# A change to a kernel

A Trainium2 kernel in raw Bass for eight cores. Each change is traced through the code before it is run; then its result is given, and at the end why.

## The inputs

From the reference program:

~~~python
kernel_name = 'mk_seq_postln_d1_jaxref_1024_b21275'
def setup_inputs(seed: int = 0):
    np.random.seed(seed)
    _w = jnp.asarray
    def _L0_attn_setup():
        import jax, jax.numpy as jnp
        import numpy as np
        B, S, D, K = (4, 4096, 1024, 64)
        key = jax.random.key(seed)
        kx, kq, kk, kv, ko = jax.random.split(key, 5)
        scale = 1.0 / np.sqrt(D)
        return {'x': jax.random.normal(kx, (B, S, D), dtype=jnp.float32), 'Wq': jax.random.uniform(kq, (K, D), dtype=jnp.float32, minval=-scale, maxval=scale), 'Wk': jax.random.uniform(kk, (K, D), dtype=jnp.float32, minval=-scale, maxval=scale), 'Wv': jax.random.uniform(kv, (K, D), dtype=jnp.float32, minval=-scale, maxval=scale), 'Wo': jax.random.uniform(ko, (D, K), dtype=jnp.float32, minval=-1.0 / np.sqrt(K), maxval=1.0 / np.sqrt(K))}
    _L0_attn_in = _L0_attn_setup()
    def _L0_ffn_setup():
        import jax, jax.numpy as jnp
        import numpy as np
        B, S, H, E, K, F = (4, 2048, 1024, 8, 512, 4096)
        key = jax.random.key(seed)
        k0, k1, k2, k3 = jax.random.split(key, 4)
        sc = lambda d: 1.0 / np.sqrt(d).astype(np.float32)
        return {'x': jax.random.normal(k0, (B, S, H), jnp.float32), 'Wg': jax.random.normal(k1, (E, H), jnp.float32) * sc(H), 'W1': jax.random.normal(k2, (E, H, F), jnp.float32) * sc(H), 'b1': jnp.zeros((E, F), jnp.float32), 'W2': jax.random.normal(k3, (E, F, H), jnp.float32) * sc(F), 'b2': jnp.zeros((E, H), jnp.float32)}
    _L0_ffn_in = _L0_ffn_setup()
    _d = {
        "L0_attn_x": _L0_attn_in["x"],
        "L0_attn_Wq": _L0_attn_in["Wq"],
        "L0_attn_Wk": _L0_attn_in["Wk"],
        "L0_attn_Wv": _L0_attn_in["Wv"],
        "L0_attn_Wo": _L0_attn_in["Wo"],
        "L0_ffn_Wg": _L0_ffn_in["Wg"],
        "L0_ffn_W1": _L0_ffn_in["W1"],
        "L0_ffn_b1": _L0_ffn_in["b1"],
        "L0_ffn_W2": _L0_ffn_in["W2"],
        "L0_ffn_b2": _L0_ffn_in["b2"],
    }
    _x0 = _d["L0_attn_x"]
    _d["L0_attn_x"] = jax.random.normal(jax.random.fold_in(jax.random.key(seed), 1), (8, 2048, 1024), dtype=_x0.dtype)
    del _x0
    return _d
~~~

## The kernel

This version passes the check below. Parts that the changes do not touch are left out, as marked.

~~~python
import numpy as np
import ml_dtypes
import concourse.bass as bass
import concourse.mybir as mybir
from concourse.bass_utils import run_bass_kernel_spmd
from contextlib import ExitStack
F32 = mybir.dt.float32
BF16 = mybir.dt.bfloat16
I32 = mybir.dt.int32
AF = mybir.ActivationFunctionType
ALU = mybir.AluOpType
IOA = bass.IndirectOffsetOnAxis
AX = mybir.AxisListType.X
S = 2048
D = 1024
HT = 8
E = 8
F = 4096
FT = 32
QD = 64
KSEL = 512
NCH = S // 128
NG = 4
NS = KSEL // 128
EPS = 1e-5
ROUNDS = 10
ROUNDS0 = 6
RING = 14
NPC = 16
T_FFN = FT + 2 * (3 + NS)
V_FFN = 2 * NS
S_ORDER = [[0, 1, 2, 3], [2, 3, 0, 1]]
AM_OFF = [0, 512, 896, 1152]
EARLY = 6
def piece_done(gi):
    e, k = divmod(gi, NPC)
    if k < 8:
        return e * T_FFN + 4 * (k + 1)
    hh, q = divmod(k - 8, 4)
    base = e * T_FFN + FT + hh * (3 + NS)
    return base + (q + 1 if q < 3 else 3 + NS)
def out_done(e, hh, i):
    return e * T_FFN + FT + hh * (3 + NS) + 3 + i + 1
def build_program():
    nc = bass.Bass("TRN2", target_bir_lowering=False)
    def din(name, shape, dt=F32):
        return nc.dram_tensor(name, shape, dt, kind="ExternalInput").ap()
# ... lines 48 to 58 left out
    cf_d = din("cf", [128, 128])
    step_d = din("step", [128, ROUNDS * 8], I32)
    step0_d = din("step0", [128, ROUNDS0 * 32], I32)
    out_d = nc.dram_tensor("out", [S, D], F32, kind="ExternalOutput").ap()
    x1acc = nc.dram_tensor("x1acc", [S, D], F32, kind="Internal").ap()
    x1bf = nc.dram_tensor("x1bf", [S, D], BF16, kind="Internal").ap()
    with ExitStack() as st_:
        def sb(name, shape, dt=F32):
            return st_.enter_context(nc.sbuf_tensor(name, shape, dt))
        def sem(name):
            return st_.enter_context(nc.semaphore(name))
# ... lines 70 to 73 left out
        outsb = sb("outsb", [128, NS, D], F32)
        pick_a = sb("pick_a", [128, NCH, 128], BF16)
        def h1T(k_):
            return big0[:, k_ * KSEL:(k_ + 1) * KSEL]
# ... lines 78 to 81 left out
        def two_slots(i):
            return ring[:, i:i + 2, :].rearrange("p s f -> p (s f)").bitcast(F32)
# ... lines 84 to 87 left out
        x2 = ring[:, 2:10, :].rearrange("p s f -> p (s f)").bitcast(F32).rearrange(
            "p (c d) -> p c d", d=D)
        xsel = [t.bitcast(F32).rearrange("p (c d) -> p c d", d=D)
                for t in (exg[:].rearrange("p s d -> p (s d)"), exT2[0][:])]
        pre_f = two_slots(6)
        wkvq_f = pre_f[:, 0:1536]
        woT_f = pre_f[0:QD, 1536:2560]
        woN_f = pre_f[:, 2560:3072].rearrange("p (k m) -> p k m", k=HT)
        part = [pre_f[:, 3072 + 128 * i:3200 + 128 * i] for i in range(2)]
        pre_b = exg[:].rearrange("p s d -> p (s d)")
        wkvq_b = pre_b[:, 0:1536].rearrange("p (k m) -> p k m", k=HT)
        KVb = pre_b[:, 1536:2048]
        Qb = [pre_b[0:QD, 2048 + 512 * i:2560 + 512 * i] for i in range(2)]
        woT_b = pre_b[0:QD, 3072:4096]
        pick_f = pick_a[:].rearrange("p c t -> p (c t)").bitcast(F32)
        exp_k = pick_f[0:QD, 0:512]
        exp_q = pick_f[0:QD, 512:1024]
        pre_g = two_slots(4)
        num_f = pre_g[0:QD + 1, 0:512]
        wg_f = pre_g[:, 512:768].rearrange("p (k e) -> p k e", k=HT)
        wg_c = pre_g[:, 768:1024].rearrange("p (k e) -> p k e", k=HT)
        mean_w = pre_g[:, 1024:1152]
        pre_h = pre_g[:, 1152:2560].bitcast(BF16)
        amb = pre_h[:, 0:1280]
        num_b = pre_h[0:QD, 1280:1792]
        kvt = pre_h[:, 1792:2312].rearrange("p (c m) -> p c m", c=4)
        sq_scr = sb("sq_scr", [128, D], BF16)
        state_f = sb("state_f", [QD, QD + 1])
        kv_b = sb("kv_b", [QD, QD + 1], BF16)
        wg_s = sb("wg_s", [128, 32])
        wg_m = sb("wg_m", [128, 32])
        gw_e = sb("gw_e", [QD + 1, 9])
        one_row = sb("one_row", [1, 512], BF16)
        kbias = sb("kbias", [1, 128], BF16)
        ones_b = sb("ones_b", [1, 128], BF16)
        deneps = sb("deneps", [128, NCH])
        rden = sb("rden", [128, NCH])
        gdr = sb("gdr", [128, NCH, E])
        lgx = sb("lgx", [128, NCH, E])
        lg = sb("lg", [128, NCH, E])
        lmax = sb("lmax", [128, NCH])
        esum = sb("esum", [128, NCH])
        erec = sb("erec", [128, NCH])
        e_sb = sb("e_sb", [128, NCH, E])
        sums = sb("sums", [128, NCH, 2])
        ssq = sb("ssq", [128, NCH])
        mean1 = sb("mean1", [128, NCH])
        msq1 = sb("msq1", [128, NCH])
        var1 = sb("var1", [128, NCH])
        ln1 = sb("ln1", [128, NCH])
        rstd1 = sb("rstd1", [128, NCH])
        nmr1 = sb("nmr1", [128, NCH])
        sm_sb = sb("sm_sb", [128, NCH, E])
        sel_a = outsb[:].rearrange("p c d -> p (c d)")
        sel_f = sel_a[:, 0:1536].rearrange("p (n m) -> p n m", m=128)
        step_s = sel_a[:, 1536:1616].bitcast(I32).rearrange("p (r k) -> p r k", k=8)
        step0_s = sel_a[:, 1616:1808].bitcast(I32).rearrange("p (r k) -> p r k", k=32)
        cand0 = sel_a[:, 1808:1840].bitcast(I32)
        kept0 = sel_a[:, 1840:1872]
        thr0 = sel_a[:, 1872:1873]
        past0 = sel_a[:, 1873:1874]
        p0 = sel_a[:, 1888:1904]
        sums0 = sel_a[:, 1904:1968]
        run0 = sel_a[:, 1968:2000]
        rank0 = sel_a[:, 2000:2032]
        slot0_i = sel_a[:, 2032:2048].bitcast(I32)
        ab0_i = sel_a[:, 2048:2080].bitcast(I32)
        cnt0 = sel_a[:, 2080:2096].bitcast(BF16)
        in0 = sel_a[:, 2096:2112].bitcast(BF16)
        ge0 = sq_scr[:, 0:512].rearrange("p (k c) -> p k c", c=NCH)
        prob, gt, eq, gt_run, eq_run, slot_t = [sel_f[:, i, :] for i in range(6)]
        gres = sel_f[:, 6, :].rearrange("p (c e) -> p c e", e=E)
        slot_i = sel_f[:, 7, :].bitcast(I32).rearrange("p (c e) -> p c e", e=E)
        ab_i = sel_f[:, 8:10, :].bitcast(I32).rearrange("p t (c e) -> p t c e", e=E)
        ge = sq_scr[:, 0:896].rearrange("p (k t) -> p k t", k=7)
        gsplit = sb("gsplit", [128, NCH, E, 3], BF16)
        cand = sb("cand", [128, 8], I32)
        cnt = sb("cnt", [128, 8], BF16)
        kept = sb("kept", [128, 8])
        thr = sb("thr", [128, 1])
        zero = sb("zero", [128, 128])
        tot = sb("tot", [128, 2], BF16)
        base = sb("base", [128, 4])
        slot_a = sb("slot_a", [128, NCH, E], BF16)
        slot_b = sb("slot_b", [128, NCH, E], BF16)
        pick_b = sb("pick_b", [128, NCH, NS], BF16)
        pay = sb("pay", [128, NCH, NS, 5], BF16)
        dg = sb("dg", [128, NS, 5])
        gsum = sb("gsum", [128, NS])
        G2 = [sb(f"G{i}", [128, NS]) for i in range(2)]
        idx2 = [sb(f"idx{i}", [128, NS], I32) for i in range(2)]
        b1f = sb("b1f", [128, E, FT])
        b2bf = sb("b2bf", [1, D], BF16)
        b2bc = sb("b2bc", [128, D], BF16)
        cb = sb("cb_s", [128, 1060], BF16)
        cf = sb("cf_s", [128, 128])
        cns = sb("cns", [128, 2])
        identb = cb[:, 0:128]
        cmask = cb[:, 128:640]
        tri_m = cmask[:, 0:128]
        ones_m = cmask[:, 128:256]
        same = cb[:, 640:768]
        before = cb[:, 768:896]
        ids_sb = cb[:, 896:928].rearrange("p (c t) -> p c t", t=2)
        iota_s = cb[:, 928:1060]
        identf = cf[:]
        C_EPS = cns[:, 0:1]
        C_NEG = cns[0:QD, 1:2]
        half_st = sb("half_st", [128, NCH, 12])
        mv = sb("mv", [128, NCH, 2])
        lnv = sb("lnv", [128, NCH])
        rstd2 = sb("rstd2", [128, NCH])
# ... lines 200 to 206 left out
        bank = [st_.enter_context(nc.psum_tensor(f"bank{i}", [128, 512], F32))
# ... lines 208 to 224 left out
        s_woN = sem("s_woN")
        s_step = sem("s_step")
        s_b1 = sem("s_b1")
        s_xn = [sem(f"s_xn{g}") for g in range(NG)]
# ... lines 229 to 269 left out
        s_x1b = sem("s_x1b")
        s_nb = sem("s_nb")
        s_x1st = [sem(f"s_x1st{g}") for g in range(NG)]
        s_probT = sem("s_probT")
        s_cnt0 = sem("s_cnt0")
# ... lines 275 to 300 left out
        s_var2 = sem("s_var2")
        s_ln2 = sem("s_ln2")
        s_rstd2 = sem("s_rstd2")
        s_shift2 = sem("s_shift2")
        s_norm2 = sem("s_norm2")
        s_ost = sem("s_ost")
        s_xsel = sem("s_xsel")
        s_fvar = sem("s_fvar")
        s_fln = sem("s_fln")
        s_frstd = sem("s_frstd")
        s_fshift = sem("s_fshift")
        s_fnorm = sem("s_fnorm")
        s_fout = sem("s_fout")
        s_vself = sem("s_vself")
        block = st_.enter_context(nc.Block())
        @block.sync
        def _(sync):
            def load_xT(g):
                if g >= 2:
                    sync.wait_ge(s_gx, g - 1)
                sync.dma_start(out=xTf[g % 2].rearrange("p k t -> p (k t)"),
                               in_=xT_d[g]).then_inc(s_xT[g], 16)
            def load_xn(g):
                sync.dma_start(
                    out=xn[g],
                    in_=x_d[512 * g:512 * (g + 1), :].rearrange("(c p) d -> p c d", p=128),
                ).then_inc(s_xn[g], 16)
            sync.dma_start(out=wg_f.rearrange("p k e -> p (k e)"),
                           in_=wg_d).then_inc(s_wg, 16)
            sync.dma_start(out=wkvq_f, in_=wkvq_d).then_inc(s_wkvq, 16)
            for h, s_half in ((0, s_xT[0]), (1, s_xTh)):
                sync.dma_start(
                    out=xTf[0][:, 4 * h:4 * h + 4, :].rearrange("p k t -> p (k t)"),
                    in_=xT_d[0, :, 2048 * h:2048 * (h + 1)]).then_inc(s_half, 16)
            sync.dma_start(out=cb[:], in_=cb_d).then_inc(s_cst, 16)
            sync.dma_start(out=woN_f.rearrange("p k m -> p (k m)"),
                           in_=woN_d).then_inc(s_woN, 16)
            load_xT(1)
            sync.dma_start(out=woT_f, in_=woT_d).then_inc(s_woT, 16)
            sync.dma_start(out=cf[:], in_=cf_d).then_inc(s_cst, 16)
            load_xn(0)
            load_xT(2)
            load_xn(1)
            load_xT(3)
            load_xn(2)
            load_xn(3)
            for g in range(NG):
                sync.wait_ge(s_norm, 4 * (g + 1))
                sync.dma_start(
                    out=x1acc[512 * g:512 * (g + 1), :].rearrange("(c p) d -> p c d", p=128),
                    in_=xn[g]).then_inc(s_x1st[g], 16)
                sync.wait_ge(s_nb, 4 * (g + 1))
                sync.dma_start(
                    out=x1bf[512 * g:512 * (g + 1), :].rearrange("(c p) d -> p c d", p=128),
                    in_=x1b[g]).then_inc(s_x1b, 16)
                if g == 1:
                    sync.wait_ge(s_x1st[0], 16)
                    sync.dma_start(out=step_s.rearrange("p r k -> p (r k)"),
                                   in_=step_d).then_inc(s_step, 16)
                    sync.dma_start(out=step0_s.rearrange("p r k -> p (r k)"),
                                   in_=step0_d).then_inc(s_step, 16)
            sync.wait_ge(s_gsc, 16 * NS * (E - 1))
            for c in range(NCH):
                if c % 2 == 0:
                    sync.wait_ge(s_tffn, piece_done((E - 1) * NPC + 2 + c // 2))
                sync.dma_start(out=x2[:, c, :],
                               in_=x1acc[128 * c:128 * (c + 1), :]).then_inc(s_x2ld[c], 16)
            for c in range(NCH):
                sync.wait_ge(s_norm2, c + 1)
                sync.dma_start(out=out_d[128 * c:128 * (c + 1), :],
                               in_=x2[:, c, :]).then_inc(s_ost, 16)
            sync.wait_ge(s_ost, 16 * NCH)
        @block.gpsimd
        def _(gpsimd):
            def wload(gi):
                e, k = divmod(gi, NPC)
                if gi >= RING:
                    gpsimd.wait_ge(s_tffn, piece_done(gi - RING))
                src = w1_d[e, k] if k < 8 else w2_d[e, (k - 8) // 4, (k - 8) % 4]
                gpsimd.dma_start(out=ring[:, gi % RING, :],
                                 in_=src).then_inc(s_wld[gi % RING], 16)
            def gathers(e):
                gpsimd.wait_ge(s_idx, e + 1)
                if e > 0:
                    gpsimd.wait_ge(s_ext, NS * e)
                for sN in range(NS):
                    gpsimd.indirect_dma_start(
                        exg[:, sN, :], None,
                        x1bf, IOA(idx2[e % 2][:, sN:sN + 1], 0),
                    ).then_inc(s_gat0[sN] if e == 0 else s_gat, 16)
            def b2load(e):
                if e > 0:
                    gpsimd.wait_ge(s_b2m, 2 * e)
                gpsimd.dma_start(out=b2bf[:], in_=b2_d[e:e + 1, :]).then_inc(s_b2p, 16)
            def scatter_adds(e):
                if e > 0:
                    gpsimd.wait_ge(s_gsc, 16 * NS * e)
                gpsimd.wait_ge(s_vffn, e * V_FFN + V_FFN)
                for sN in range(NS):
                    gpsimd.indirect_dma_start(
                        x1acc, IOA(idx2[e % 2][:, sN:sN + 1], 0),
                        outsb[:, sN, :], None,
                        compute_op=ALU.add,
                    ).then_inc(s_gsc, 16)
            gpsimd.wait_ge(s_woT, 16)
            gpsimd.tensor_copy(woT_b, woT_f).then_inc(s_woTb, 1)
            b2load(0)
            def cast_hi(g):
                gpsimd.wait_ge(s_xT[g], 16)
                gpsimd.wait_ge(s_xTc, g)
                if g >= 2:
                    gpsimd.wait_ge(s_q, g - 1)
                gpsimd.tensor_copy(xTb[g % 2][:, 4:8, :],
                                   xTf[g % 2][:, 4:8, :]).then_inc(s_xTc, 1)
            def norm(g):
                gpsimd.wait_ge(s_nmr, g + 1)
                for c in range(4 * g, 4 * g + 4):
                    gpsimd.tensor_scalar(xn[g][:, c % 4, :], xn[g][:, c % 4, :],
                                         rstd1[:, c:c + 1], nmr1[:, c:c + 1],
                                         ALU.mult, ALU.add).then_inc(s_norm, 1)
                if g < 2:
                    gpsimd.wait_ge(s_gx, 3)
                else:
                    gpsimd.wait_ge(s_q, g + 1)
                gpsimd.wait_ge(s_norm, 4 * (g + 1))
                for c in range(4):
                    gpsimd.tensor_copy(x1b[g][:, c, :], xn[g][:, c, :]).then_inc(s_nb, 1)
            cast_hi(1)
            cast_hi(2)
            cast_hi(3)
            gpsimd.wait_ge(s_xn[3], 16)
            for gi in range(4):
                wload(gi)
            norm(0)
            norm(1)
            norm(2)
            gpsimd.wait_ge(s_del, 4 * NG)
            wload(4)
            wload(5)
            norm(3)
            gpsimd.wait_ge(s_x1b, 16 * NG)
            gathers(0)
            wload(6)
            wload(7)
            for g in range(NG):
                gpsimd.wait_ge(s_x1st[g], 16)
            for gi in range(8, RING):
                wload(gi)
            for gi in range(RING, E * NPC):
                e, k = divmod(gi - RING, NPC)
                wload(gi)
                if k == 0 and e > 0:
                    scatter_adds(e - 1)
                if k == (3 if e > 0 else 6) and e + 1 < E:
                    gathers(e + 1)
                if k == 8 and e + 1 < E:
                    b2load(e + 1)
            gpsimd.wait_ge(s_ext, NS * E)
            gpsimd.wait_ge(s_gsc, 16 * NS * (E - 1))
            for sN in range(NS):
                gpsimd.indirect_dma_start(
                    xsel[sN // 2][:, sN % 2, :], None,
                    x1acc, IOA(idx2[(E - 1) % 2][:, sN:sN + 1], 0),
                ).then_inc(s_xsel, 16)
            gpsimd.wait_ge(s_ost, 16 * NCH)
            for i in range(NS):
                sN = S_ORDER[1][i]
                gpsimd.wait_ge(s_fnorm, i + 1)
                gpsimd.indirect_dma_start(
                    out_d, IOA(idx2[(E - 1) % 2][:, sN:sN + 1], 0),
                    outsb[:, sN, :], None,
                ).then_inc(s_fout, 16)
            gpsimd.wait_ge(s_fout, 16 * NS)
        @block.tensor
        def _(tensor):
            def mm_kv(g, lo, hi):
                for kt in range(lo, hi):
                    mm = tensor.matmul(bank[0][:], wkvq_b[:, kt, 0:128], xTb[g % 2][:, kt, :],
                                       start=False, stop=(kt == HT - 1))
                return mm
            def mm_q(g, lo, hi):
                for kt in range(lo, hi):
                    mm = tensor.matmul(bank[1][0:QD, :], wkvq_b[:, kt, 128:192],
                                       xTb[g % 2][:, kt, :],
                                       start=False, stop=(kt == HT - 1))
                return mm
            def bias_kv():
                tensor.matmul(bank[0][:], kbias[:], one_row[:], start=True, stop=False)
            def bias_q():
                tensor.matmul(bank[1][0:QD, :], ones_b[0:1, 0:QD], one_row[:],
                              start=True, stop=False)
            def t_kv(g):
                tensor.wait_ge(s_feat, 2 * g - 1)
                tensor.wait_ge(s_vb, g)
                if g >= 2:
                    tensor.wait_ge(s_x1p, 4 * (g - 2) + 1)
                bias_kv()
                tensor.wait_ge(s_xTb, g + 1)
                mm_kv(g, 0, 4)
                tensor.wait_ge(s_xTc, g + 1)
                mm_kv(g, 4, HT).then_inc(s_kv, 1)
            def t_q(g):
                tensor.wait_ge(s_feat, 2 * g)
                bias_q()
                mm_q(g, 0, HT).then_inc(s_q, 1)
            def t_gate(g):
                if g > 0:
                    tensor.wait_ge(s_part, g)
                    tensor.wait_ge(s_amb, 4 * g)
                for kt in range(HT):
                    for c in range(4):
                        mm = tensor.matmul(gx_ps[32 * c:32 * (c + 1), :], wg_c[:, kt, :],
                                           xTf[g % 2][:, kt, 128 * c:128 * (c + 1)],
                                           start=(kt == 0), stop=(kt == HT - 1))
                mm.then_inc(s_gx, 1)
# ... lines 516 to 548 left out
            def t_gd(g):
                if g + 1 < NG:
                    tensor.wait_ge(s_feat, 2 * g + 4)
                tensor.wait_ge(s_part, g + 1)
                tensor.transpose(xt_ps, part[g % 2], identf)
                tensor.wait_ge(s_numf, g + 1)
                for c in range(4):
                    mm = tensor.matmul(gd_ps[:, c, :], num_f[:, 128 * c:128 * (c + 1)], gw_e[:],
                                       start=True, stop=True)
                mm.then_inc(s_gd, 1)
            def t_delta(g, c, b):
                tensor.matmul(bank[b][:], num_b[:, 128 * c:128 * (c + 1)],
                              woT_b[:, 0:512], start=True, stop=True)
                tensor.matmul(bank[b + 1][:], num_b[:, 128 * c:128 * (c + 1)],
                              woT_b[:, 512:1024], start=True, stop=True).then_inc(s_del, 1)
# ... lines 564 to 611 left out
            def t_round(r):
                tensor.wait_ge(s_cnt, r + 1)
                tensor.matmul(bank[3][:, 0:8], same, cnt[:],
                              start=True, stop=True).then_inc(s_sum, 1)
            def t_base():
                tensor.wait_ge(s_tot, 1)
                tensor.matmul(bank[3][:, 0:2], before, tot[:], start=True, stop=True)
                tensor.matmul(bank[3][:, 2:4], same, tot[:],
                              start=True, stop=True).then_inc(s_base, 1)
            def t_slots():
                tensor.wait_ge(s_slot, 1)
                tensor.transpose(bank[2][:, 0:128], slot_t, identf).then_inc(s_slotT, 1)
# ... lines 624 to 633 left out
            def t_dispatch(e):
                tensor.wait_ge(s_pick, e + 1)
                for c in range(NCH):
                    mm = tensor.matmul(ps_gd, pick_a[:, c, :],
                                       pay[:, c, :, :].rearrange("p s v -> p (s v)"),
                                       start=(c == 0), stop=(c == NCH - 1))
                mm.then_inc(s_disp, 1)
            def t_exT(e, sN):
                if e == 0:
                    tensor.wait_ge(s_gat0[sN], 16)
                elif sN == 0:
                    tensor.wait_ge(s_gat, 16 * NS * e)
                if NS * e + sN >= 2:
                    tensor.wait_ge(s_exe, NS * e + sN - 1)
                for kt in range(HT):
                    mm = tensor.transpose(ps_ex[sN % 2][:, 128 * kt:128 * (kt + 1)],
                                          exg[:, sN, 128 * kt:128 * (kt + 1)], identb)
                mm.then_inc(s_ext, 1)
            def t_b2(e, hh):
                tensor.wait_ge(s_b2p, 16 * (e + 1))
                if 2 * e + hh > 0:
                    tensor.wait_ge(s_b2c, 2 * e + hh)
                tensor.matmul(bank[7][:], ones_b[:], b2bf[0:1, 512 * hh:512 * (hh + 1)],
                              start=True, stop=True).then_inc(s_b2m, 1)
            def t_last_half():
                e = E - 1
                for i in range(NS):
                    sN = S_ORDER[1][i]
                    tensor.wait_ge(s_vffn, e * V_FFN + sN + 1)
                    for q in range(4):
                        gi = e * NPC + 12 + q
                        tensor.wait_ge(s_wld[gi % RING], 16 * (gi // RING + 1))
                        for f in range(8):
                            mm = tensor.matmul(PS4[sN][:],
                                               h1T(8 * q + f)[:, 128 * sN:128 * (sN + 1)],
                                               slot[gi % RING][:, f, :],
                                               start=(q == 0 and f == 0),
                                               stop=(q == 3 and f == 7))
# ... lines 672 to 679 left out
            for e in range(E):
                AB = e * FT
                VB = e * V_FFN
                tensor.wait_ge(s_exe, NS * (e + 1))
                for g8 in range(8):
                    if g8 == 2 and 0 < e < E - 1:
                        t_dispatch(e + 1)
                    if (g8 == 3 or g8 == 5) and e > 0:
                        t_b2(e, (g8 - 3) // 2)
                    gi = e * NPC + g8
                    tensor.wait_ge(s_wld[gi % RING], 16 * (gi // RING + 1))
                    for jj in range(4):
                        kk = g8 * 4 + jj
                        if e == 0:
                            if kk % 2 == 0 and kk < 2 * (ROUNDS - 2):
                                t_round(2 + kk // 2)
                            elif kk == 17:
# ... lines 697 to 705 left out
                        for kt in range(HT):
                            mm = tensor.matmul(bank[kk % 2][:],
                                               slot[gi % RING][:, kt, 128 * jj:128 * (jj + 1)],
                                               exT2[e % 2][:, kt * KSEL:(kt + 1) * KSEL],
                                               start=(kt == 0), stop=(kt == HT - 1))
# ... lines 711 to 713 left out
                for hh in range(2):
# ... lines 715 to 717 left out
                    for q in range(4):
                        gi = e * NPC + 8 + 4 * hh + q
                        tensor.wait_ge(s_wld[gi % RING], 16 * (gi // RING + 1))
                        if hh == 0:
                            tensor.wait_ge(s_affn, AB + 8 * (q + 1))
                        for i in range(NS):
# ... lines 724 to 728 left out
                            for f in range(8):
                                mm = tensor.matmul(PS4[sN][:],
                                                   h1T(8 * q + f)[:, 128 * sN:128 * (sN + 1)],
                                                   slot[gi % RING][:, f, :],
                                                   start=(q == 0 and f == 0),
                                                   stop=(q == 3 and f == 7))
# ... lines 735 to 745 left out
        def _(vector):
            vcnt = [0]
            def vg(ins):
                ins.then_inc(s_vself, 1)
                vcnt[0] += 1
                vector.wait_ge(s_vself, vcnt[0])
            def cast_lo(g):
                vector.wait_ge(s_xT[g], 16)
                if g >= 2:
                    vector.wait_ge(s_q, g - 1)
                vector.tensor_copy(xTb[g % 2][:, 0:4, :],
                                   xTf[g % 2][:, 0:4, :]).then_inc(s_xTb, 1)
            def feats(g):
                vector.wait_ge(s_exp, 2 * g + 1)
                if g > 0:
                    vector.wait_ge(s_am, g)
                vector.scalar_tensor_tensor(KVb[0:QD, :], exp_k, 1.0, bank[0][0:QD, :],
                                            ALU.min, ALU.max).then_inc(s_feat, 1)
                vector.wait_ge(s_exp, 2 * g + 2)
                vector.scalar_tensor_tensor(Qb[g % 2], exp_q, 1.0, bank[1][0:QD, :],
                                            ALU.min, ALU.max).then_inc(s_feat, 1)
            def stats_a(g):
                cs = slice(4 * g, 4 * g + 4)
                vg(vector.tensor_tensor(mean1[:, cs], sums[:, cs, 0], sums[:, cs, 1], ALU.add))
                vg(vector.tensor_scalar_mul(mean1[:, cs], mean1[:, cs], 1.0 / D))
                vg(vector.tensor_tensor(msq1[:, cs], mean1[:, cs], mean1[:, cs], ALU.mult))
                vector.wait_ge(s_sq, 4 * g + 4)
                vector.scalar_tensor_tensor(var1[:, cs], ssq[:, cs], 1.0 / D, msq1[:, cs],
                                            ALU.mult, ALU.subtract).then_inc(s_var, 1)
# ... lines 775 to 787 left out
            def stats_c(g):
                cs = slice(4 * g, 4 * g + 4)
                vector.wait_ge(s_esm, g + 1)
                vg(vector.reduce_sum(esum[:, cs].unsqueeze(2), e_sb[:, cs, :], AX))
                vg(vector.reciprocal(erec[:, cs], esum[:, cs]))
                vector.tensor_tensor(
                    sm_sb[:, cs, :], e_sb[:, cs, :],
                    erec[:, cs].unsqueeze(2).broadcast_to((128, 4, E)),
                    ALU.mult).then_inc(s_sm, 1)
# ... lines 797 to 810 left out
            def masks(g):
                vector.wait_ge(s_am, g + 1)
                for j in range(4):
                    n = 128 * (4 - j)
                    vector.tensor_tensor(amb[:, AM_OFF[j]:AM_OFF[j] + n],
                                         am_ps[j], cmask[:, 0:n],
                                         ALU.mult).then_inc(s_amb, 1)
            def x_plus_attn(g, c, b):
                cc = 4 * g + c
                vector.wait_ge(s_del, cc + 1)
                vector.scalar_tensor_tensor(
                    xn[g][:, c, 0:512], bank[b][:], rden[:, cc:cc + 1],
                    xn[g][:, c, 0:512], ALU.mult, ALU.add,
                    accum_out=sums[:, cc, 0:1])
                vector.scalar_tensor_tensor(
                    xn[g][:, c, 512:1024], bank[b + 1][:], rden[:, cc:cc + 1],
                    xn[g][:, c, 512:1024], ALU.mult, ALU.add,
                    accum_out=sums[:, cc, 1:2]).then_inc(s_x1p, 1)
# ... lines 829 to 886 left out
                if e > 0:
                    vector.wait_ge(s_disp, e)
                vector.tensor_tensor(
                    pick_a[:],
                    slot_a[:, :, e].unsqueeze(2).broadcast_to((128, NCH, 128)),
                    iota_s[:, 0:128].unsqueeze(1).broadcast_to((128, NCH, 128)),
                    ALU.is_equal)
                vg(vector.tensor_tensor(
                    pick_b[:],
                    slot_b[:, :, e].unsqueeze(2).broadcast_to((128, NCH, NS)),
                    iota_s[:, 128:128 + NS].unsqueeze(1).broadcast_to((128, NCH, NS)),
                    ALU.is_equal))
                vector.tensor_tensor(
                    pay[:, :, :, 0:2],
                    pick_b[:].unsqueeze(3).broadcast_to((128, NCH, NS, 2)),
                    ids_sb.unsqueeze(2).broadcast_to((128, NCH, NS, 2)),
                    ALU.mult)
                vector.tensor_tensor(
                    pay[:, :, :, 2:5],
                    pick_b[:].unsqueeze(3).broadcast_to((128, NCH, NS, 3)),
                    gsplit[:, :, e, :].unsqueeze(2).broadcast_to((128, NCH, NS, 3)),
                    ALU.mult).then_inc(s_pick, 1)
            def slots_of(e):
                if e >= 2:
                    vector.wait_ge(s_gsc, 16 * NS * (e - 1))
                vector.wait_ge(s_disp, e + 1)
                vg(vector.tensor_copy(dg[:].rearrange("p s v -> p (s v)"), ps_gd))
                vector.scalar_tensor_tensor(idx2[e % 2][:], dg[:, :, 1], 128.0,
                                            dg[:, :, 0], ALU.mult,
                                            ALU.add).then_inc(s_idx, 1)
                vg(vector.tensor_tensor(gsum[:], dg[:, :, 2], dg[:, :, 3], ALU.add))
                vg(vector.tensor_tensor(G2[e % 2][:], gsum[:], dg[:, :, 4], ALU.add))
            def b2_fill(e):
                vector.wait_ge(s_b2c, 2 * e + 2)
                for sN in range(NS):
                    vector.tensor_scalar(outsb[:, sN, :], b2bc[:], G2[e % 2][:, sN:sN + 1],
                                         None, ALU.mult).then_inc(s_b2v, 1)
            def b2_copy(e):
                for hh in range(2):
                    hs = slice(512 * hh, 512 * (hh + 1))
                    vector.wait_ge(s_b2m, 2 * e + hh + 1)
                    vector.tensor_copy(b2bc[:, hs], bank[7][:]).then_inc(s_b2c, 1)
            def gate_part(r):
                if r == 0:
                    vg(vector.tensor_copy(gsplit[:, :, :, 0], sm_sb[:]))
                elif r == 1:
                    vg(vector.tensor_tensor(gres, sm_sb[:], gsplit[:, :, :, 0], ALU.subtract))
                elif r == 2:
                    vg(vector.tensor_copy(gsplit[:, :, :, 1], gres))
                elif r == 3:
                    vg(vector.tensor_tensor(gsplit[:, :, :, 2], gres, gsplit[:, :, :, 1],
                                            ALU.subtract))
            def first_slots():
                vector.wait_ge(s_sm, NG)
                vector.wait_ge(s_step, 32)
                vg(vector.tensor_copy(p0, sm_sb[:, :, 0]))
                vg(vector.memset(thr0, 0.0))
                for r in range(ROUNDS0):
                    vg(vector.tensor_tensor(cand0, thr0.bitcast(I32).broadcast_to((128, 32)),
                                            step0_s[:, r, :], ALU.bitwise_or))
                    vg(vector.tensor_tensor(
                        ge0, p0.unsqueeze(1).broadcast_to((128, 32, NCH)),
                        cand0.bitcast(F32).unsqueeze(2).broadcast_to((128, 32, NCH)),
                        ALU.is_ge))
                    with nc.allow_low_precision(reason="counts up to 16 are exact in bf16"):
                        vector.reduce_sum(cnt0.unsqueeze(2), ge0, AX).then_inc(s_cnt0, 1)
                    gate_part(r)
                    vector.wait_ge(s_sum0, r + 1)
                    vg(vector.scalar_tensor_tensor(kept0, bank[3][:, 0:32], float(KSEL),
                                                   cand0.bitcast(F32),
                                                   ALU.is_ge, ALU.mult))
                    vg(vector.reduce_max(thr0, kept0, AX))
                vector.tensor_scalar(in0[:, 0:NCH], p0, thr0, None, ALU.is_gt)
                vector.tensor_scalar(in0[:, NCH:2 * NCH], p0, thr0, None,
                                     ALU.is_equal).then_inc(s_in0, 1)
                vector.wait_ge(s_rank0, 1)
                vg(vector.tensor_copy(sums0, bank[3][:, 0:64]))
                vector.tensor_tensor_scan(run0[:, 0:16], sums0[:, 32:48], zero[:, 0:16], 0.0,
                                          ALU.add, ALU.add)
                vg(vector.tensor_tensor_scan(run0[:, 16:32], sums0[:, 48:64], zero[:, 0:16], 0.0,
                                             ALU.add, ALU.add))
                vector.tensor_scalar_add(past0, run0[:, 15:16], -4097.0)
                vg(vector.tensor_tensor(rank0, run0, sums0[:, 32:64], ALU.subtract))
                vg(vector.tensor_tensor(rank0, rank0, sums0[:, 0:32], ALU.add))
                vector.wait_ge(s_in0, 1)
                vector.scalar_tensor_tensor(run0[:, 0:16], rank0[:, 0:16], -4097.0,
                                            in0[:, 0:16], ALU.add, ALU.mult)
                vg(vector.scalar_tensor_tensor(run0[:, 16:32], rank0[:, 16:32], past0,
                                               in0[:, 16:32], ALU.add, ALU.mult))
                vg(vector.scalar_tensor_tensor(slot0_i, run0[:, 0:16], 4096.0, run0[:, 16:32],
                                               ALU.add, ALU.add))
                vector.tensor_single_scalar(ab0_i[:, 0:16], slot0_i, 127, ALU.bitwise_and)
                vg(vector.tensor_single_scalar(ab0_i[:, 16:32], slot0_i, 7,
                                               ALU.arith_shift_right))
                vector.tensor_copy(slot_a[:, :, 0], ab0_i[:, 0:16])
                vg(vector.tensor_copy(slot_b[:, :, 0], ab0_i[:, 16:32]))
            def all_slots():
                vector.wait_ge(s_probT, 1)
                vg(vector.tensor_copy(prob, bank[2][:, 0:128]))
                for r in range(ROUNDS):
                    vg(vector.tensor_tensor(cand[:],
                                            thr[:].bitcast(I32).broadcast_to((128, 8)),
                                            step_s[:, r, :], ALU.bitwise_or))
                    with nc.allow_low_precision(reason="counts up to 128 are exact in bf16"):
                        for k in range(1, 8):
                            ins = vector.tensor_scalar(ge[:, k - 1, :], prob,
                                                       cand[:, k:k + 1].bitcast(F32), None,
                                                       ALU.is_ge, ALU.add,
                                                       accum_out=cnt[:, k:k + 1])
                    ins.then_inc(s_cnt, 1)
                    vector.wait_ge(s_sum, r + 1)
# ... lines 998 to 1019 left out
                                            ALU.add, ALU.add).then_inc(s_slot, 1)
                vector.wait_ge(s_slotT, 1)
                vg(vector.tensor_copy(slot_i.rearrange("p c e -> p (c e)"),
                                      bank[2][:, 0:128]))
                vector.tensor_single_scalar(ab_i[:, 0, :, :], slot_i, 127, ALU.bitwise_and)
                vg(vector.tensor_single_scalar(ab_i[:, 1, :, :], slot_i, 7,
                                               ALU.arith_shift_right))
                vector.tensor_copy(slot_a[:], ab_i[:, 0, :, :])
                vg(vector.tensor_copy(slot_b[:], ab_i[:, 1, :, :]))
            first_slots()
            picks(0)
            slots_of(0)
            b2_copy(0)
            all_slots()
            for e in range(E - 1):
                picks(e + 1)
                if e > 0:
                    b2_copy(e)
                slots_of(e + 1)
                if e > 0:
                    vector.wait_ge(s_gsc, 16 * NS * e)
                else:
                    for g in range(NG):
                        vector.wait_ge(s_x1st[g], 16)
                b2_fill(e)
                vector.wait_ge(s_b2v, NS * (e + 1))
                for hh in range(2):
                    for i in range(NS):
                        sN = S_ORDER[hh][i]
                        hs = slice(512 * hh, 512 * (hh + 1))
                        vector.wait_ge(s_tffn, out_done(e, hh, i))
                        vector.scalar_tensor_tensor(outsb[:, sN, hs], PS4[sN][:],
                                                    G2[e % 2][:, sN:sN + 1], outsb[:, sN, hs],
                                                    ALU.mult, ALU.add).then_inc(s_vffn, 1)
            def stats2(c):
                vector.wait_ge(s_x2ld[c], 16)
                vector.bn_stats(half_st[:, c, 0:6], x2[:, c, 0:512])
                vg(vector.bn_stats(half_st[:, c, 6:12], x2[:, c, 512:1024]))
                vector.bn_aggr(mv[:, c, :], half_st[:, c, :]).then_inc(s_var2, 1)
            def shift_of(c):
                vector.wait_ge(s_rstd2, c + 1)
                vector.scalar_tensor_tensor(shift2[:, c:c + 1], mv[:, c, 0:1], -1.0,
                                            rstd2[:, c:c + 1], ALU.mult,
                                            ALU.mult).then_inc(s_shift2, 1)
            def last_half(hh, i):
                e = E - 1
                sN = S_ORDER[hh][i]
                hs = slice(512 * hh, 512 * (hh + 1))
                vector.wait_ge(s_tffn, out_done(e, hh, i))
                vector.scalar_tensor_tensor(outsb[:, sN, hs], PS4[sN][:],
                                            G2[e % 2][:, sN:sN + 1],
                                            xsel[sN // 2][:, sN % 2, hs],
                                            ALU.mult, ALU.add).then_inc(s_vffn, 1)
                vector.wait_ge(s_vffn, e * V_FFN + NS * hh + i + 1)
                vg(vector.bn_stats(fin_st[:, sN, 6 * hh:6 * hh + 6], outsb[:, sN, hs]))
            EARLY_CH = 2
            b2_copy(E - 1)
            vector.wait_ge(s_xsel, 16 * NS)
            vector.wait_ge(s_b2c, 2 * E)
            for sN in range(NS):
                xs = xsel[sN // 2][:, sN % 2, :]
                vector.scalar_tensor_tensor(xs, b2bc[:], G2[(E - 1) % 2][:, sN:sN + 1], xs,
                                            ALU.mult, ALU.add).then_inc(s_b2v, 1)
            stats2(0)
            for c in range(EARLY_CH):
                stats2(c + 1)
                shift_of(c)
            vector.wait_ge(s_b2v, NS * E)
            for i in range(NS):
                last_half(0, i)
            def fin_var(i):
                sN = S_ORDER[1][i]
                last_half(1, i)
                vector.bn_aggr(fin_mv[:, sN, :], fin_st[:, sN, :]).then_inc(s_fvar, 1)
            for c in range(EARLY_CH, NCH):
                if c + 1 < NCH:
                    stats2(c + 1)
                shift_of(c)
                if c in (10, 13):
                    fin_var((c - 10) // 3)
            def fin_shift_of(i):
                sN = S_ORDER[1][i]
                vector.wait_ge(s_frstd, i + 1)
                vector.scalar_tensor_tensor(fin_shift[:, sN:sN + 1], fin_mv[:, sN, 0:1], -1.0,
                                            fin_rstd[:, sN:sN + 1], ALU.mult,
                                            ALU.mult).then_inc(s_fshift, 1)
            fin_shift_of(0)
            fin_shift_of(1)
            fin_var(2)
            fin_shift_of(2)
            fin_var(3)
            fin_shift_of(3)
        @block.scalar
        def _(scalar):
            scalar.dma_start(out=b1f[:].rearrange("p e f -> p (e f)"),
                             in_=b1_d).then_inc(s_b1, 16)
            def exp_kv(g):
                scalar.wait_ge(s_kv, g + 1)
                if g > 0:
                    scalar.wait_ge(s_feat, 2 * g)
                scalar.activation(exp_k, bank[0][0:QD, :], AF.Exp,
                                  bias=C_NEG).then_inc(s_exp, 1)
                if g > 0:
                    scalar.wait_ge(s_am, g)
                scalar.activation(KVb[QD:128, :], bank[0][QD:128, :],
                                  AF.Copy).then_inc(s_vb, 1)
            def exp_of_q(g):
                scalar.wait_ge(s_q, g + 1)
                scalar.activation(exp_q, bank[1][0:QD, :], AF.Exp,
                                  bias=C_NEG).then_inc(s_exp, 1)
            def parts(g):
                scalar.wait_ge(s_gx, g + 1)
                if g >= 2:
                    scalar.wait_ge(s_gd, g - 1)
                scalar.activation(part[g % 2], gx_ps, AF.Copy).then_inc(s_part, 1)
            def squares(g, c):
                cc = 4 * g + c
                scalar.wait_ge(s_x1p, cc + 1)
                if cc > 0:
                    scalar.wait_ge(s_sq, cc)
                scalar.activation(sq_scr[:], xn[g][:, c, :], AF.Square,
                                  accum_out=ssq[:, cc:cc + 1]).then_inc(s_sq, 1)
            def rstd_of_x1(g):
                cs = slice(4 * g, 4 * g + 4)
                scalar.wait_ge(s_var, g + 1)
                scalar.activation(ln1[:, cs], var1[:, cs], AF.Ln,
                                  bias=C_EPS).then_inc(s_ln, 1)
                scalar.wait_ge(s_ln, g + 1)
                scalar.activation(rstd1[:, cs], ln1[:, cs], AF.Exp,
                                  scale=-0.5).then_inc(s_rstd, 1)
            def e_soft(g):
                cs = slice(4 * g, 4 * g + 4)
                scalar.wait_ge(s_lgm, g + 1)
                scalar.activation(e_sb[:, cs, :], lg[:, cs, :], AF.Exp).then_inc(s_esm, 1)
            scalar.wait_ge(s_init, 1)
            exp_kv(0)
            exp_of_q(0)
            parts(0)
            for g in range(NG):
                scalar.wait_ge(s_kvt, g + 1)
                if g > 0:
                    scalar.wait_ge(s_st, g)
                scalar.activation(kvt[:, :, 0:128],
                                  kvt_ps.rearrange("p (c m) -> p c m", c=4),
                                  AF.Copy).then_inc(s_kvts, 1)
                if g == 0:
                    exp_kv(1)
                    exp_of_q(1)
                    parts(1)
                else:
# ... lines 1170 to 1190 left out
            def a_exT(e):
                for sN in range(NS):
                    scalar.wait_ge(s_ext, NS * e + sN + 1)
                    scalar.activation(
                        exT2[e % 2][:].rearrange("p (k s) -> p k s", k=HT)[
                            :, :, 128 * sN:128 * (sN + 1)],
                        ps_ex[sN % 2].rearrange("p (k s) -> p k s", k=HT),
                        AF.Copy).then_inc(s_exe, 1)
# ... lines 1199 to 1207 left out
            def rstd_of(c):
                scalar.wait_ge(s_var2, c + 1)
                scalar.activation(lnv[:, c:c + 1], mv[:, c, 1:2], AF.Ln,
                                  bias=C_EPS).then_inc(s_ln2, 1)
                scalar.wait_ge(s_ln2, c + 1)
                scalar.activation(rstd2[:, c:c + 1], lnv[:, c:c + 1], AF.Exp,
                                  scale=-0.5).then_inc(s_rstd2, 1)
# ... lines 1215 to 1222 left out
            def fin_rstd_of(i):
                sN = S_ORDER[1][i]
                scalar.wait_ge(s_fvar, i + 1)
                scalar.activation(fin_ln[:, sN:sN + 1], fin_mv[:, sN, 1:2], AF.Ln,
                                  bias=C_EPS).then_inc(s_fln, 1)
                scalar.wait_ge(s_fln, i + 1)
                scalar.activation(fin_rstd[:, sN:sN + 1], fin_ln[:, sN:sN + 1], AF.Exp,
                                  scale=-0.5).then_inc(s_frstd, 1)
# ... lines 1231 to 1238 left out
def _consts():
# ... lines 1240 to 1244 left out
    before = same & (i[:, None] // E < i[None, :] // E)
    t = i[:, None] + 128 * np.arange(NCH)[None, :]
    ids = np.stack([t % 128, t // 128], axis=-1).reshape(128, NCH * 2)
    iota = np.tile(np.concatenate([i, np.arange(NS)])[None, :], (128, 1))
    cb = np.concatenate([np.eye(128), cmask, same, before, ids, iota], axis=1).astype(bf)
    cf = np.eye(128).astype(np.float32)
    step = np.arange(8)[None, :] << (27 - 3 * np.arange(ROUNDS))[:, None]
    step = np.tile(step.reshape(1, 8 * ROUNDS), (128, 1)).astype(np.int32)
    step0 = np.arange(32)[None, :] << (25 - 5 * np.arange(ROUNDS0))[:, None]
    step0 = np.tile(step0.reshape(1, 32 * ROUNDS0), (128, 1)).astype(np.int32)
    return dict(cb=cb, cf=cf, step=step, step0=step0)
def _rows_by_tile(w):
    n, m = w.shape
    return np.ascontiguousarray(
        w.reshape(n // 128, 128, m).transpose(1, 0, 2)).reshape(128, -1)
def _w1_tiles(w1):
    w = np.asarray(w1).reshape(E, 8, 128, 8, 512)
    return np.ascontiguousarray(w.transpose(0, 3, 2, 1, 4)).reshape(E, 8, 128, 4096)
def _w2_tiles(w2):
    w = np.asarray(w2).reshape(E, 4, 8, 128, 2, 512)
    return np.ascontiguousarray(w.transpose(0, 4, 1, 3, 2, 5)).reshape(E, 2, 4, 128, 4096)
def kernel(L0_attn_x, L0_attn_Wq, L0_attn_Wk, L0_attn_Wv, L0_attn_Wo,
           L0_ffn_Wg, L0_ffn_W1, L0_ffn_b1, L0_ffn_W2, L0_ffn_b2):
    x = np.asarray(L0_attn_x)
    B = x.shape[0]
# ... lines 1270 to 1293 left out
~~~

## The check

Each version is built for the chip and then run in the instruction-level simulator with its race detector on. The run must end, and the outputs must be finite and agree with the reference within bounds. A version can fail by a data race, a semaphore race, a deadlock, NaN or inf, wrong values, a read of memory that it has not written, or a refusal by the build. The simulator fills memory that was never written with NaN and refuses most reads of bytes that still belong to an earlier tile.

## Change 1, to the kernel above

~~~diff
--- before.py
+++ after.py
@@ -140,8 +140,8 @@
         sm_sb = sb("sm_sb", [128, NCH, E])
         sel_a = outsb[:].rearrange("p c d -> p (c d)")
         sel_f = sel_a[:, 0:1536].rearrange("p (n m) -> p n m", m=128)
-        step_s = sel_a[:, 1536:1616].bitcast(I32).rearrange("p (r k) -> p r k", k=8)
-        step0_s = sel_a[:, 1616:1808].bitcast(I32).rearrange("p (r k) -> p r k", k=32)
+        step_s = sb("step_s", [128, ROUNDS, 8], I32)
+        step0_s = pre_f[:, 3328:3520].bitcast(I32).rearrange("p (r k) -> p r k", k=32)
         cand0 = sel_a[:, 1808:1840].bitcast(I32)
         kept0 = sel_a[:, 1840:1872]
         thr0 = sel_a[:, 1872:1873]
@@ -353,13 +353,8 @@
                 sync.dma_start(
                     out=x1bf[512 * g:512 * (g + 1), :].rearrange("(c p) d -> p c d", p=128),
                     in_=x1b[g]).then_inc(s_x1b, 16)
-                if g == 1:
-                    sync.wait_ge(s_x1st[0], 16)
-                    sync.dma_start(out=step_s.rearrange("p r k -> p (r k)"),
-                                   in_=step_d).then_inc(s_step, 16)
-                    sync.dma_start(out=step0_s.rearrange("p r k -> p (r k)"),
-                                   in_=step0_d).then_inc(s_step, 16)
             sync.wait_ge(s_gsc, 16 * NS * (E - 1))
+            sync.wait_ge(s_xsel, 16 * NS)
             for c in range(NCH):
                 if c % 2 == 0:
                     sync.wait_ge(s_tffn, piece_done((E - 1) * NPC + 2 + c // 2))
@@ -448,9 +443,9 @@
                 wload(gi)
             for gi in range(RING, E * NPC):
                 e, k = divmod(gi - RING, NPC)
-                wload(gi)
                 if k == 0 and e > 0:
                     scatter_adds(e - 1)
+                wload(gi)
                 if k == (3 if e > 0 else 6) and e + 1 < E:
                     gathers(e + 1)
                 if k == 8 and e + 1 < E:
@@ -939,6 +934,7 @@
             def first_slots():
                 vector.wait_ge(s_sm, NG)
                 vector.wait_ge(s_step, 32)
+                vector.wait_ge(s_x1st[0], 16)
                 vg(vector.tensor_copy(p0, sm_sb[:, :, 0]))
                 vg(vector.memset(thr0, 0.0))
                 for r in range(ROUNDS0):
@@ -1072,7 +1068,6 @@
                                             ALU.mult, ALU.add).then_inc(s_vffn, 1)
                 vector.wait_ge(s_vffn, e * V_FFN + NS * hh + i + 1)
                 vg(vector.bn_stats(fin_st[:, sN, 6 * hh:6 * hh + 6], outsb[:, sN, hs]))
-            EARLY_CH = 2
             b2_copy(E - 1)
             vector.wait_ge(s_xsel, 16 * NS)
             vector.wait_ge(s_b2c, 2 * E)
@@ -1080,10 +1075,6 @@
                 xs = xsel[sN // 2][:, sN % 2, :]
                 vector.scalar_tensor_tensor(xs, b2bc[:], G2[(E - 1) % 2][:, sN:sN + 1], xs,
                                             ALU.mult, ALU.add).then_inc(s_b2v, 1)
-            stats2(0)
-            for c in range(EARLY_CH):
-                stats2(c + 1)
-                shift_of(c)
             vector.wait_ge(s_b2v, NS * E)
             for i in range(NS):
                 last_half(0, i)
@@ -1091,7 +1082,8 @@
                 sN = S_ORDER[1][i]
                 last_half(1, i)
                 vector.bn_aggr(fin_mv[:, sN, :], fin_st[:, sN, :]).then_inc(s_fvar, 1)
-            for c in range(EARLY_CH, NCH):
+            stats2(0)
+            for c in range(NCH):
                 if c + 1 < NCH:
                     stats2(c + 1)
                 shift_of(c)
@@ -1111,6 +1103,10 @@
             fin_shift_of(3)
         @block.scalar
         def _(scalar):
+            scalar.dma_start(out=step_s[:].rearrange("p r k -> p (r k)"),
+                             in_=step_d).then_inc(s_step, 16)
+            scalar.dma_start(out=step0_s.rearrange("p r k -> p (r k)"),
+                             in_=step0_d).then_inc(s_step, 16)
             scalar.dma_start(out=b1f[:].rearrange("p e f -> p (e f)"),
                              in_=b1_d).then_inc(s_b1, 16)
             def exp_kv(g):
~~~

### Trace

1. The diff, hunk by hunk.
 - `step_s` becomes its own SBUF tensor, 10·8·4 = 320 bytes per partition. `step0_s` moves from `sel_a` (that is, `outsb`) to `pre_f[:, 3328:3520]`.
 - sync: the `if g == 1` block goes, with its `s_x1st[0]` wait and both step loads. A wait `s_xsel >= 64` is added before the `x2` loads.
 - gpsimd: `scatter_adds(e - 1)` is issued before `wload(gi)` at k == 0.
 - vector `first_slots`: a wait on `s_x1st[0] >= 16` is added.
 - vector tail: `EARLY_CH` and the early `stats2`/`shift_of` go. `stats2(0)` and the loop over all 16 chunks now follow `last_half(0, i)`.
 - scalar: both step loads open its stream, adding 16 each to `s_step`.

2. Where does `step0_s` lie? `pre_f` is `two_slots(6)`, 4096 fp32 words over ring slots 6 and 7. `wkvq_f` is 0–1535, `woT_f` 1536–2559, `woN_f` 2560–3071, and `part` 3072–3327. Words 3328–3519 have no other printed name within `pre_f`, and they fall in slot 7 (words 2048–4095). The next writer is `wload(7)`, issued after `gathers(0)`, which waits `s_idx >= 1`. That increment comes from `slots_of(0)`, after `first_slots`, whose last read of `step0_s` (r = 5) is followed by a self-wait in `vg`. The reuse is ordered.

3. Are both tables written before they are read? `step_d` and `step0_d` add 16 each, and `vector.wait_ge(s_step, 32)` asks for the whole sum. The Trainium skill warns that a partial count over two DMAs on one semaphore proves nothing, but 32 is the total. The first reads, `step0_s[:, 0, :]` and later `step_s[:, 0, :]`, come after it on the same engine. Shapes are 80 and 192 words, as in the inputs.

4. The removed sync block carried more than a load. On the old path, at g == 1, sync had passed these in order: `s_norm >= 4`, `s_nb >= 4`, `s_norm >= 8`, `s_nb >= 8`, `s_x1st[0] >= 16`. Only then did it issue the step loads. So the old `s_step >= 32` told vector three things: the tables had landed, the store of `xn[0]` was finished, and the first eight gpsimd copies were finished. The new wait restores the store only; the copies need a check.

5. Which memory do the copies read? `norm(0)` runs `gpsimd.tensor_copy(x1b[g][:, c, :], xn[g][:, c, :]).then_inc(s_nb, 1)` for c = 0..3, reading `xn[0]`. The alias lines for `xn` are left out. The printed lines point to `outsb` as its home: the old code waited on `s_x1st[0]` alone before writing `sel_a`, the change puts the same wait before vector's first `sel_a` write, and `xn[0]` and `outsb` are both [128, 4, 1024] fp32. The first new writes are then `p0` (words 1888–1903) and `thr0` (1872), inside chunk c = 1 of `xn[0]` (words 1024–2047). `cnt0` and `in0`, from word 2080, lie in chunk 2.

6. Does `s_x1st[0] >= 16` imply the copies are done? Sync issues that store after `s_norm >= 4`. The gpsimd copies begin after the same `s_norm >= 4` plus `s_gx >= 3`. Store and copies are two readers released side by side. Sync's own `s_nb >= 4` wait comes after the store is issued, so the store's completion says nothing of `s_nb`.

7. Does `s_sm >= 4` imply it? `s_sm` is raised by vector in `stats_c` after `s_esm`, which scalar raises in `e_soft` after `s_lgm`. The printed chain behind that runs through `s_rstd`, `s_var`, `s_sq`, `s_x1p` and `s_del`: vector, scalar and tensor work on the statistics. gpsimd enters it through `s_xTc` from `cast_hi` and `s_woTb`, both before `norm(0)`. `norm` consumes `s_nmr` and raises `s_norm` and `s_nb`, whose printed waiters are sync and gpsimd itself. `stats_b` and part of the vector loop are left out, but a wait on `s_nb` there has no printed trace.

8. Could another wait on vector close it? Before the first write of `p0` only `s_sm`, `s_step` and `s_x1st[0]` stand. `s_step` now comes from scalar's first two DMAs, hence with no history. gpsimd signals after `norm(0)`, such as `s_wld`, `s_gat0` and later `s_norm`, reach vector only after `first_slots`. So a gpsimd read of `xn[0]` chunk 1 and vector's write of `p0` have no ordering path. In time the copies will probably be over, since group 3 must finish first, but the order rests on timing alone. The Trainium skill's overview says engines run in parallel and synchronize only through semaphores.

9. Remaining place: the swapped scatter. At gi = 14 + 16e, `scatter_adds(e - 1)` waits `s_vffn >= 8e`. That needs pieces up to 16e − 1, and pieces through 16e + 13 are already issued. For e = 1 the pieces reach 29 against a need of 15; for e = 7, 125 against 111. Its other wait, `s_gsc >= 64(e-1)`, depends on the preceding scatter. `slots_of(e)`, on which vector's expert e − 1 output depends, asks for the same count. No cycle.

10. Remaining place: the `s_xsel` wait on sync. The `xsel` gathers need `s_ext >= 32` and `s_gsc >= 448`, neither of which needs an `x2` load. They follow `wload(127)`, which waits for piece 113, the second W1 piece of expert 7, and PE reaches it without `x2`. No cycle.

11. Remaining place: the vector tail. `last_half(0, i)` now precedes `stats2(0)`. It needs `s_tffn` and `xsel`, not `x2`. The `x2` loads wait for pieces 114 to 121, whose slots 2..9 match `ring[:, 2:10]`. Scalar's order of `rstd_of` against its last activations is left out, so no stall can be shown. `shift_of(c)` still follows `stats2(c)`, and `fin_var(0)` and `fin_var(1)` still run at c = 10 and 13.

12. Weighing: space grows by 320 bytes, the moved tables are ordered, and the tail shows no cycle. The fault that stands is step 8: vector overwrites `xn[0]` bytes that gpsimd's bf16 copies read, since the lost `s_nb` ordering was replaced by `s_x1st[0]` alone. It holds on every schedule as an unordered pair, whether or not the values suffer. The forecast is a data race reported at the first `outsb` writes of `first_slots`; what remains open is a hidden wait or alias.

Verdict before the run: it fails with a data race (chance of passing: 14 in 100).

### Result

The version failed with a data race.

~~~text
RaceCondition: Single-core race (core 0)
WRITE(outsb) without proper synchronization with prior op READ(outsb) which is Pool instruction #19, but this WRITE is only synchronized with Pool instructions through #17.
Prior Instruction I-167 :  PL TensorCopy out=[dt.bfloat16@big0_set+1024:[[16384, 128], [1, 1024]]] in=[dt.float32@outsb_set+1024:[[4096, 128], [1, 1024]]]  update:S[s_nb]++1
Current Instruction I-6442 : DVE TensorCopy out=[dt.float32@outsb_set+1888:[[4096, 128], [1, 16]]] in=[dt.float32@sm_sb_set:[[128, 128], [8, 16]]]  update:S[s_vself]++1
~~~

## Trying a fix

Step 8 found this. Prior I-167 is Pool #19, the `s_nb` copy reading `outsb`+1024; current I-6442 is the `p0` write at `outsb`+1888, ordered only through Pool #17. Vector needs `s_nb >= 4`, covering all four `xn[0]` copies, beside its `s_x1st[0]` wait.

~~~diff
--- before.py
+++ after.py
@@ -936,4 +936,5 @@
                 vector.wait_ge(s_step, 32)
                 vector.wait_ge(s_x1st[0], 16)
+                vector.wait_ge(s_nb, 4)
                 vg(vector.tensor_copy(p0, sm_sb[:, :, 0]))
                 vg(vector.memset(thr0, 0.0))
~~~

The first four `s_nb` increments come from the copies of `xn[0]`, so the wait orders them before every later vector write to `outsb`. Gpsimd reaches `norm(0)` without anything from `first_slots`, so no cycle arises, and sync already waits for the same count. Left-out scalar lines could still hide a stall behind the moved `stats2(0)`, and other lost orderings may show; both seem less likely than a pass. Chance of passing: 84 in 100.

The patched version passed the check.

The run confirms that the added wait removes the reported race and that no stall or second race shows; the patched version was not run on a chip. The patch cures the fault: four counts are exactly the four copies of `xn[0]`. Vector can no longer make the first write of `first_slots` before those copies end, but every line of the change stays. The scatter swap, the `s_xsel` wait and the moved tail passed only together, so none is proven alone. The left-out scalar lines hid no stall.

## Why change 1 failed

The deciding rule is from the code and the Trainium skill's overview: engines run in parallel and are ordered only by semaphores, so one reader's completion does not by itself cover another reader. Before the change, sync's waits on `s_nb` stood ahead of the step loads, and `s_step >= 32` carried them to vector. On a chip the overwrite is possible, giving wrong rows in `x1bf`; how likely it is has not been shown (not run).

The trace in hindsight. The forecast was right, by the real cause. Steps 4 and 6 to 8 decided it.

Step 5 is false in "the old code waited on `s_x1st[0]` alone": sync had also passed `s_nb` 4 and 8 before the step loads, as step 4 lists.

Step 5's alias rested on left-out lines; the message settles it, since the copy reads `outsb`. Step 7's open point, a hidden wait on `s_nb`, is settled too. The trace named no second fault, and the patched version shows that the scatter swap, the `s_xsel` wait and the moved tail pass the check together.

To carry over. When a load is moved to another queue, list every wait that its old queue had passed before it, and check that each reader or writer of the aliased bytes still gets that ordering; a store's completion does not by itself cover another engine's reads of the same source.
